# A change to a kernel

A Trainium2 kernel in raw Bass. Each change is traced through the code before it is run; then its result is given, and at the end why.

## The inputs

From the reference program:

~~~python
kernel_name = 'mk_seq_preln_d1_jaxref_r8_3b8beb'
~~~

The reference program's inputs, by name, type and shape:

~~~text
L0_attn_x: float32 [2, 1024, 512]
L0_attn_wq: float32 [4096, 512]
L0_attn_wk: float32 [1024, 512]
L0_attn_wv: float32 [1024, 512]
L0_attn_wo: float32 [512, 4096]
L0_ffn_gate_q: int32 [1792, 512]
L0_ffn_gate_absmax: float32 [14336]
L0_ffn_up_q: int32 [1792, 512]
L0_ffn_up_absmax: float32 [14336]
L0_ffn_down_q: int32 [512, 1792]
L0_ffn_down_absmax: float32 [14336]
~~~

## The kernel

This version passes the check below. Parts that the changes do not touch are left out, as marked.

~~~python
from contextlib import ExitStack
import concourse.bass as bass
import concourse.mybir as mybir
import numpy as np
F32 = mybir.dt.float32
F32R = mybir.dt.float32r
I32 = mybir.dt.int32
ALU = mybir.AluOpType
ACT = mybir.ActivationFunctionType
AX = mybir.AxisListType
P = 128
BATCH, SEQ, D = 2, 1024, 512
N_KV, GROUP, HD, WINDOW = 8, 4, 128, 64
# ... lines 14 to 17 left out
KC = D // P
STEP = 512
TILES = BATCH * SEQ // P
SEQ_TILES = SEQ // P
ITS = BATCH * N_KV
STEPS = 2 * ITS
BLOCKS = STEP // QBLOCK
BANKS = BLOCKS // 2
MT = M_FFN // P
PAIRS = MT // 2
CH = 256
NF_CHUNKS = 3 * D // CH
NF_PER_STEP = NF_CHUNKS // 2
NF_ITS = MT
V_AT, K_AT, Q_AT = 0, KC * HD, 2 * KC * HD
QKV_COLS = Q_AT + KC * GROUP * HD
WO_COLS = GROUP * D
NF_LINES = [
# ... lines 36 to 43 left out
]
def times(i, c, per, off):
# ... lines 46 to 51 stand in the diff
        w_ffn = nc.dram_tensor("w_ffn_dram", (MT, P, 3 * D), F32).ap()
        sems = {}
        def sem(name):
            if name not in sems:
                sems[name] = ctx.enter_context(nc.semaphore(name))
            return sems[name]
        def sb(stack, name, shape, dt=F32):
            return stack.enter_context(nc.sbuf_tensor(name, shape, dt))
        resid = sb(ctx, "resid", [P, TILES, D])
        ident = sb(ctx, "ident", [P, P])
        stats = sb(ctx, "stats", [P, TILES, 6])
        meanvar = sb(ctx, "meanvar", [P, TILES, 2])
# ... lines 64 to 69 stand in the diff
            qkv_hi = sb(att, "qkv_hi", [P, QKV_COLS], F32R)
# ... lines 71 to 77 stand in the diff
            vwin_hi = sb(att, "vwin_hi", [P, BLOCKS, HD], F32R)
            vwin_lo = sb(att, "vwin_lo", [P, BLOCKS, HD], F32R)
            masked_s = sb(att, "masked_s", [P, 2, 4, P])
            probs = sb(att, "probs", [P, 2, 4, P])
            pT_hi = sb(att, "pT_hi", [P, 2, 2, 2 * P], F32R)
            pT_lo = sb(att, "pT_lo", [P, 2, 2, 2 * P], F32R)
            oT_hi = sb(att, "oT_hi", [P, GROUP, STEP], F32R)
            oT_lo = sb(att, "oT_lo", [P, GROUP, STEP], F32R)
            mask = sb(att, "mask", [P, 2, P])
            rowmax = sb(att, "rowmax", [P, 2, 4])
# ... lines 88 to 107 stand in the diff
        def o_slot(oT, j):
            return oT[:, :, 2 * QBLOCK * j:2 * QBLOCK * (j + 1)].rearrange("p h (b q) -> p b h q", b=2)
        def o_psum(j):
            return ps_o[j % 2][:].rearrange("p (b h q) -> p b h q", b=2, h=GROUP)
# ... lines 112 to 124 stand in the diff
                sp.dma_start(w_raw[:, 0:WO_COLS], w_o[g]).then_inc(sem("raw_loaded"), 16)
            def nf_place(i, it, m):
                col = m * CH
                return (bass.ds(it if i is None else i + it, 1), slice(col, col + CH))
            def nf_load(i, it, m):
                tile, cols = nf_place(i, it, m)
                if i is not None or it or m >= 2:
                    sp.wait_ge(sem("nf_lines_done"), times(i, 2 * it, NF_PER_STEP, m - 1))
                    sp.wait_ge(sem("nf_dequantised"), times(i, 2 * it, NF_PER_STEP, m - 1))
# ... lines 134 to 136 left out
                for half in range(2):
                    sp.dma_start(nf_am[64 * half:64 * half + 64, m % 2, :],
                                 absmax[tile, half, cols].broadcast_to([64, CH])).then_inc(loaded, 16)
            def nf_store(i, it, m):
                tile, cols = nf_place(i, it, m)
                sp.wait_ge(sem("nf_dequantised"), times(i, 2 * it, NF_PER_STEP, m + 1))
                sp.dma_start(w_ffn[tile, :, cols].rearrange("o p c -> (o p) c"),
                             nf_line[:, m % 2, 0, :]).then_inc(sem(f"nf_stored{m % 2}"), 16)
            def iteration(i, it, g, next_g, nf):
# ... lines 146 to 150 left out
                for m in range(1, NF_CHUNKS) if nf else ():
                    nf_load(i, it, m)
                    if m == NF_CHUNKS - 1 and next_g is not None:
                        load_qkv(i, it + 1, next_g)
# ... lines 155 to 164 stand in the diff
            iteration(None, N_KV - 1, N_KV - 1, 0, True)
            with sp.Fori(0, NF_ITS - N_KV) as i:
                iteration(i, N_KV, group(i, 0), group(i, 1), True)
            nf_store(None, NF_ITS - 1, NF_CHUNKS - 1)
            iteration(None, NF_ITS, NF_ITS - N_KV, NF_ITS - N_KV + 1, False)
# ... lines 170 to 181 stand in the diff
                sp.dma_start(out[t * P:(t + 1) * P, :], resid[:, t, :]).then_inc(sem("stored"), 16)
            sp.wait_ge(sem("stored"), 16 * TILES)
        @block.gpsimd
        def _(pool):
            pool.memset(ident[:], 0.0).then_inc(sem("ident_zero"), 1)
# ... lines 187 to 206 left out
            pool.memset(mask[:, 0, 0:WINDOW], MASKED).then_inc(sem("mask_ready"), 1)
            def waits_end():
# ... lines 209 to 215 stand in the diff
                for k in range(at, to):
                    cols = slice(512 * k, 512 * k + 512)
                    if k == at:
                        waits_end()
                    pool.tensor_scalar(qkv_hi[:, cols], w_raw[:, cols], 1.0, 0.0, ALU.mult, ALU.add
                                       ).then_inc(sem("qkv_rounded"), 1)
                    pool.wait_ge(sem("qkv_rounded"), times(i, 2 * it, last // 2, k + 1))
                    pool.tensor_tensor(qkv_lo[:, cols], w_raw[:, cols], qkv_hi[:, cols].bitcast(F32),
                                       ALU.subtract).then_inc(sem("qkv_split"), 1)
            def split_wo(i, it):
                pool.wait_ge(sem("raw_loaded"), times(i, 2 * it, 16, 32))
# ... lines 227 to 229 left out
                for k in range(GROUP):
# ... lines 231 to 234 left out
                    pool.tensor_tensor(wo_lo[:, k, :], raw, wo_hi[:, k, :].bitcast(F32),
                                       ALU.subtract).then_inc(sem("wo_split"), 1)
            def nf_lines(i, it, m):
# ... lines 238 to 242 left out
                L = [nf_line[:, m % 2, j, :] for j in range(8)]
                pool.tensor_scalar(L[3], q, 1.0, -7.0, ALU.mult, ALU.add).then_inc(sem("nf_shifted"), 1)
# ... lines 245 to 247 left out
                for j in (0, 1, 2, 4, 5, 6):
                    shift, slope, intercept = NF_LINES[j]
                    last = pool.tensor_scalar(L[j], {0: q, 7: L[3], 8: L[7]}[shift], slope, intercept,
                                              ALU.mult, ALU.add)
                last.then_inc(sem("nf_six_lines"), 1)
                pool.wait_ge(sem("nf_six_lines"), times(i, 2 * it, NF_PER_STEP, m + 1))
                waits_end()
                for j in (3, 7):
                    _, slope, intercept = NF_LINES[j]
                    last = pool.tensor_scalar(L[j], L[j], slope, intercept, ALU.mult, ALU.add)
                last.then_inc(sem("nf_lines_done"), 1)
            def normalise(i, c, j):
                pool.wait_ge(sem("rsum_ready"), times(i, c, 4, j + 1))
                p = probs[:, j % 2]
                pool.tensor_tensor(p, p, rsum[:, j % 2, :, None].broadcast_to([P, 4, P]),
                                   ALU.mult).then_inc(sem("normalised"), 1)
            def iteration(i, it, nf, next_nf, last=False):
# ... lines 265 to 274 left out
                if not last:
                    split_qkv(i, it + 1, 0, 2)
                for j in range(BANKS):
                    normalise(i, c + 1, j)
                    if not last:
# ... lines 280 to 286 stand in the diff
                iteration(i, 1, True, True)
# ... lines 288 to 294 stand in the diff
                for a, (t, m) in enumerate((t, m) for t in range(2) for m in kinds):
                    raw = wf_raw[:, t, m, :]
                    pool.tensor_scalar(wf_hi[:, t, m, :], raw, 1.0, 0.0, ALU.mult, ALU.add
                                       ).then_inc(sem(name + "_rounded"), 1)
                    pool.wait_ge(sem(name + "_rounded"), (off * n + a + 1) if i is None else i * n + (off * n + a + 1))
                    pool.tensor_tensor(wf_lo[:, t, m, :], raw, wf_hi[:, t, m, :].bitcast(F32),
                                       ALU.subtract).then_inc(sem(name + "_split"), 1)
            def wf_down(i, off):
                split_wf(i, off, (2,), "down")
            def round_h(i, off):
                for n in range(8):
                    tb, t = n // 2, n % 2
                    pool.wait_ge(sem("h_ready"), (8 * off + n + 1) if i is None else i * 8 + (8 * off + n + 1))
                    waits_end()
                    pool.tensor_scalar(hT_hi[:, t, STEP * tb:STEP * tb + STEP], h_full[:, t, :],
                                       1.0, None, ALU.mult).then_inc(sem("h_rounded"), 1)
# ... lines 311 to 313 left out
            with pool.Fori(0, PAIRS - 1) as i:
                round_h(i, 0)
                pool.wait_ge(sem("wf_loaded"), i * 16 + 32)
                pool.wait_ge(sem("up_ready"), i * 8 + 8)
                split_wf(i, 1, (0, 1), "gateup")
                pool.wait_ge(sem("down_ready"), i * TILES + TILES)
# ... lines 320 to 322 left out
        def _(act):
            def copy(out_, in_):
                return act.activation(out_, in_, ACT.Copy)
            def stds(t0, t1, n):
                act.wait_ge(sem("var_ready"), n)
# ... lines 328 to 339 stand in the diff
                else:
                    act.wait_ge(sem("pad_zero"), 1)
                ps = ps_r[0]
                if u == 0:
                    copy(vT[:, 1, 0:WINDOW], ps[:, STEP - WINDOW:STEP])
                copy(vT[:, u, WINDOW:], ps[:]).then_inc(sem("v_copied"), 1)
                act.wait_ge(sem("proj_ready"), times(i, c, 6, 2))
                if not first:
                    act.wait_ge(sem("score_ready"), times(i, c, 4, 0))
                ps = ps_r[1]
# ... lines 350 to 355 stand in the diff
                        "p (b q) -> p b q", b=BLOCKS)).then_inc(sem("qk_copied"), 1)
                    k = h
                    if k >= 2:
                        continue
                    act.wait_ge(sem("vwin_ready"), times(i, c, 2, k + 1))
                    if not first:
# ... lines 362 to 367 stand in the diff
                        act.wait_ge(sem("pT_ready"), times(i, c, 4, j - 1))
                    for t in range(4):
                        last = act.activation(probs[:, j % 2, t, :], masked_s[:, j % 2, t, :], ACT.Exp,
                                              bias=negmax[:, j % 2, t:t + 1], scale=SCALE,
                                              accum_out=rowsum[:, j % 2, t:t + 1])
                    last.then_inc(sem("exp_done"), 1)
# ... lines 374 to 388 left out
                pT(1)
                exps(3)
# ... lines 391 to 426 stand in the diff
                dve.bn_stats(stats[:, t, :], resid[:, t, :]).then_inc(sem("stats_ready"), 1)
                dve.wait_ge(sem("stats_ready"), n + 1)
                dve.bn_aggr(meanvar[:, t, :], stats[:, t, :]).then_inc(sem("var_ready"), 1)
# ... lines 430 to 447 stand in the diff
                L = [nf_line[:, m % 2, j, :] for j in range(8)]
# ... lines 449 to 453 left out
            def nf_combine(i, it, m):
                L = [nf_line[:, m % 2, j, :] for j in range(8)]
# ... lines 456 to 459 left out
                dve.tensor_tensor(L[3], L[1], L[5], ALU.add).then_inc(sem("nf_coded"), 1)
# ... lines 461 to 468 stand in the diff
                    rest(vwin_lo[:, w, :], ps_p[k][:].rearrange("p (w d) -> p w d", w=4),
                         vwin_hi[:, w, :]).then_inc(sem("vwin_split"), 1)
                def softmax(j):
                    dve.wait_ge(sem("score_ready"), times(i, c, 4, j + 1))
                    if not first or j >= 2:
                        dve.wait_ge(sem("exp_done"), times(i, c, 4, j - 1))
                    m = mask[:, 0:2] if u == 0 and j == 0 else mask[:, 1:2].broadcast_to([P, 2, P])
                    s = masked_s[:, j % 2]
                    dve.tensor_tensor(s.rearrange("p (b g) k -> p b g k", b=2),
                                      ps_s[j % 2][:].rearrange("p (b g k) -> p b g k", b=2, g=2),
                                      m[:, :, None, :].broadcast_to([P, 2, 2, P]),
                                      ALU.add).then_inc(sem("masked"), 1)
                    dve.wait_ge(sem("masked"), times(i, c, 4, j + 1))
# ... lines 482 to 485 left out
                def recip(j):
                    dve.wait_ge(sem("exp_done"), times(i, c, 4, j + 1))
# ... lines 488 to 497 left out
                def add_out(k):
                    if not first:
                        residual(i, c, k)
# ... lines 501 to 506 stand in the diff
                vwin(1)
# ... lines 508 to 524 left out
                oT(0)
# ... lines 526 to 609 stand in the diff
                n = 3 * len(parts)
                a = 0
                for (s_hi, s_lo), (m_hi, m_lo) in parts:
                    for s, m in ((s_hi, m_hi), (s_hi, m_lo), (s_lo, m_hi)):
# ... lines 614 to 626 stand in the diff
                    a = at + k * width + cols
                    return w[:, a:a + HD]
                product(ps_r[bank][:], [
                    ((part(qkv_hi, k), part(qkv_lo, k)), (xnT_hi[:, k, toks], xnT_lo[:, k, toks]))
                    for k in range(KC)]).then_inc(sem("proj_ready"), 1)
            def values_of(i, c):
                if c % 2 == 0:
                    pe.wait_ge(sem("qkv_split"), times(i, c, 3, 1))
                if i is not None or c >= 2:
                    pe.wait_ge(sem("out_added"), times(i, c - 2, 4, 3))
                project(i, c, V_AT, HD, 0, 0)
            def keys_of(i, c):
                if i is not None or c >= 2:
                    pe.wait_ge(sem("out_added"), times(i, c - 2, 4, 4))
# ... lines 641 to 648 stand in the diff
                    for w in range(4):
                        b = 4 * k + w
# ... lines 651 to 656 stand in the diff
                        if u == 0:
                            pe.wait_ge(sem("qkv_split"), times(i, c, 3, 6))
                    else:
                        pe.wait_ge(sem("qk_copied"), times(i, c, 5, h))
# ... lines 661 to 666 stand in the diff
                    for b in range(2):
                        keys = slice(QBLOCK * (2 * j + b), QBLOCK * (2 * j + b) + 2 * WINDOW)
                        at = (2 * b + g) * P
                        last = pe.matmul(ps_s[j % 2][:, at:at + P],
                                         qT[:, g, 2 * j + b].rearrange("p h q -> p (h q)"),
                                         kT[:, u, keys], start=True, stop=True)
                    if g == 1:
                        last.then_inc(sem("score_ready"), 1)
                def probs_T(j):
# ... lines 676 to 680 left out
                    for t in range(4):
                        last = pe.transpose(ps_p[j % 2][:, t * P:t * P + P], probs[:, j % 2, t, :], ident[:])
                    last.then_inc(sem("pT_ready"), 1)
                def values(j):
# ... lines 685 to 688 left out
                    for b in range(2):
                        last = product(ps_o[j % 2][:, b * 2 * P:(b + 1) * 2 * P], [
                            ((vwin_hi[:, 2 * j + b, :], vwin_lo[:, 2 * j + b, :]),
                             (pT_hi[:, j % 2, b, :], pT_lo[:, j % 2, b, :]))])
                    last.then_inc(sem("pv_ready"), 1)
# ... lines 694 to 696 left out
                pe.wait_ge(sem("qk_copied"), times(i, c, 5, 3))
                scores(0, 0)
                scores(1, 0)
                pe.wait_ge(sem("qk_copied"), times(i, c, 5, 5))
# ... lines 701 to 711 left out
                values(0)
# ... lines 713 to 723 stand in the diff
                pe.wait_ge(sem("oT_split"), times(i, c - 1, 4, k + 1))
                if k == 0:
                    pe.wait_ge(sem("wo_split"), times(i, (c - 1) // 2 * 2, 2, 4))
                if k < 2:
                    if c < STEPS:
                        pe.wait_ge(sem("qk_copied"), times(i, c, 5, 4 + k))
                    else:
                        pe.wait_ge(sem("out_added"), times(i, c - 2, 4, 3 + k))
                else:
                    pe.wait_ge(sem("out_added"), times(i, c - 1, 4, k - 1))
# ... lines 734 to 792 stand in the diff
    import concourse.bacc as bacc
    from concourse.bass_utils import run_bass_kernel_spmd
    def by_chunk(w, rows, cols):
        return w.reshape(rows // P, P, cols).transpose(1, 0, 2).reshape(P, -1)
# ... lines 797 to 799 left out
    w_qkv = np.stack([np.concatenate([by_chunk(wv[g * HD:(g + 1) * HD].T, D, HD),
# ... lines 801 to 823 left out
~~~

## The check

Each version is built for the chip and then run in the instruction-level simulator with its race detector on. The run must end, and the outputs must be finite and agree with the reference within bounds. A version can fail by a data race, a semaphore race, a deadlock, NaN or inf, wrong values, a read of memory that it has not written, or a refusal by the build. The simulator fills memory that was never written with NaN and refuses most reads of bytes that still belong to an earlier tile.

## Change 1, to the kernel above

~~~diff
--- before.py
+++ after.py
@@ -46,6 +46,8 @@
     const = c * per + off
     assert const >= 0
     return const if i is None else i * (2 * per) + const
+def of_pair(i, p, per, off):
+    return per * p + off if i is None else i * per + (per * p + off)
 def build(nc, x, w_qkv, w_o, codes, absmax, out):
     ctx = ExitStack()
     with ctx:
@@ -64,6 +66,15 @@
         std = sb(ctx, "std", [P, TILES])
         rstd = sb(ctx, "rstd", [P, TILES])
         eps = sb(ctx, "eps", [P, 1])
+        xn = sb(ctx, "xn", [P, 2, D])
+        w_raw = sb(ctx, "w_raw", [P, QKV_COLS])
+        wf_raw = w_raw[:].rearrange("p (t m d) -> p t m d", t=2, m=3)
+        with ExitStack() as nf4:
+            nf_q = sb(nf4, "nf_q", [P, 2, CH], I32)
+            nf_am = sb(nf4, "nf_am", [P, 2, CH])
+            nf_line = sb(nf4, "nf_line", [P, 2, 8, CH])
+        wf_hi = sb(ctx, "wf_hi", [P, 2, 3, D], F32R)
+        wf_lo = sb(ctx, "wf_lo", [P, 2, 3, D], F32R)
         with ExitStack() as att:
             xnT_hi = sb(att, "xnT_hi", [P, KC, SEQ], F32R)
             xnT_lo = sb(att, "xnT_lo", [P, KC, SEQ], F32R)
@@ -71,7 +82,6 @@
             qkv_lo = sb(att, "qkv_lo", [P, QKV_COLS], F32R)
             wo_hi = sb(att, "wo_hi", [P, GROUP, D], F32R)
             wo_lo = sb(att, "wo_lo", [P, GROUP, D], F32R)
-            w_raw = sb(att, "w_raw", [P, QKV_COLS])
             qT = sb(att, "qT", [P, GROUP // 2, BLOCKS, 2, QBLOCK])
             kT = sb(att, "kT", [P, 2, WINDOW + STEP])
             vT = sb(att, "vT", [P, 2, WINDOW + STEP])
@@ -88,20 +98,13 @@
             negmax = sb(att, "negmax", [P, 2, 4])
             rowsum = sb(att, "rowsum", [P, 2, 4])
             rsum = sb(att, "rsum", [P, 2, 4])
-            nf_q = sb(att, "nf_q", [P, 2, CH], I32)
-            nf_am = sb(att, "nf_am", [P, 2, CH])
-            nf_line = sb(att, "nf_line", [P, 2, 8, CH])
         with ExitStack() as ffn:
-            x2T_hi = sb(ffn, "x2T_hi", [P, KC, TILES * P], F32R)
-            x2T_lo = sb(ffn, "x2T_lo", [P, KC, TILES * P], F32R)
-            wf_hi = sb(ffn, "wf_hi", [P, 2, 3, D], F32R)
-            wf_lo = sb(ffn, "wf_lo", [P, 2, 3, D], F32R)
-            wf_raw = sb(ffn, "wf_raw", [P, 2, 3, D])
+            x2T = [[sb(ffn, f"x2T{b}_{part}", [P, KC, SEQ], F32R) for part in ("hi", "lo")]
+                   for b in range(BATCH)]
             hT_hi = sb(ffn, "hT_hi", [P, 2, TILES * P], F32R)
             hT_lo = sb(ffn, "hT_lo", [P, 2, TILES * P], F32R)
             silu_g = sb(ffn, "silu_g", [P, 2, STEP])
             h_full = sb(ffn, "h_full", [P, 2, STEP])
-            xn2 = sb(ffn, "xn2", [P, 2, D])
         def bank_pair(name):
             return [ctx.enter_context(nc.psum_tensor(f"{name}{k}", [P, STEP], F32)) for k in range(2)]
         ps_r, ps_s, ps_p, ps_o = (bank_pair(n) for n in ("ps_r", "ps_s", "ps_p", "ps_o"))
@@ -112,13 +115,12 @@
         block = ctx.enter_context(nc.Block())
         @block.sync
         def _(sp):
-            def load_x(c):
-                sp.dma_start(resid[:, 4 * c:4 * c + 4, :],
-                             x[4 * P * c:4 * P * (c + 1), :].rearrange("(t p) d -> p t d", p=P)
-                             ).then_inc(sem(f"x_loaded{c}"), 16)
+            def load_x(t0, t1):
+                sp.dma_start(resid[:, t0:t1, :],
+                             x[P * t0:P * t1, :].rearrange("(t p) d -> p t d", p=P)
+                             ).then_inc(sem(f"x_loaded{t0}"), 16)
             def load_qkv(i, it, g):
-                if i is not None or it:
-                    sp.wait_ge(sem("wo_split"), times(i, 2 * it, 2, 0))
+                sp.wait_ge(sem("wo_split"), times(i, 2 * it, 2, 0))
                 sp.dma_start(w_raw[:], w_qkv[g]).then_inc(sem("raw_loaded"), 16)
             def load_wo(i, it, g):
                 sp.wait_ge(sem("qkv_split"), times(i, 2 * it, 3, 6))
@@ -155,10 +157,12 @@
                     nf_store(i, it, m - 1)
                 if not nf and next_g is not None:
                     load_qkv(i, it + 1, next_g)
-            load_x(0)
-            load_qkv(None, 0, 0)
-            for c in range(1, TILES // 4):
-                load_x(c)
+            for t in range(4):
+                load_x(t, t + 1)
+            sp.dma_start(w_raw[:, 0:Q_AT], w_qkv[0, :, 0:Q_AT]).then_inc(sem("first_vk_loaded"), 16)
+            load_x(4, 8)
+            sp.dma_start(w_raw[:, Q_AT:], w_qkv[0, :, Q_AT:]).then_inc(sem("raw_loaded"), 16)
+            load_x(8, 16)
             iteration(None, 0, 0, 1, True)
             with sp.Fori(0, N_KV - 2) as i:
                 iteration(i, 1, group(i, 1), group(i, 2), True)
@@ -170,12 +174,12 @@
             iteration(None, NF_ITS + 1, N_KV - 1, None, False)
             for k in range(2):
                 sp.wait_ge(sem(f"nf_stored{k}"), 16 * MT * NF_CHUNKS // 2)
-            sp.wait_ge(sem("out_added"), 4 * STEPS)
+            sp.wait_ge(sem("wo_split"), 4 * ITS)
             for i in range(PAIRS):
                 if i:
                     sp.wait_ge(sem("gateup_split"), i * 4)
                     sp.wait_ge(sem("down_split"), i * 2)
-                sp.dma_start(wf_raw[:], w_ffn[2 * i:2 * i + 2].rearrange(
+                sp.dma_start(wf_raw, w_ffn[2 * i:2 * i + 2].rearrange(
                     "t p (m d) -> p t m d", m=3)).then_inc(sem("wf_loaded"), 16)
             for t in range(TILES):
                 sp.wait_ge(sem("down_added"), TILES * (PAIRS - 1) + t + 1)
@@ -209,7 +213,9 @@
                 pool.sem_inc(sem("pool_waits"), 1)
             def split_qkv(i, it, at, to):
                 last = QKV_COLS // 512
-                if at == 0:
+                if i is None and it == 0:
+                    pool.wait_ge(sem("raw_loaded" if at else "first_vk_loaded"), 16)
+                elif at == 0:
                     pool.wait_ge(sem("raw_loaded"), times(i, 2 * it, 16, 16))
                     if i is not None or it > 0:
                         pool.wait_ge(sem("proj_ready"), times(i, 2 * it, 6, 0))
@@ -280,7 +286,8 @@
                         split_qkv(i, it + 1, j + 2, j + 3)
                 if next_nf:
                     nf_lines(i, it + 1, 0)
-            split_qkv(None, 0, 0, QKV_COLS // 512)
+            split_qkv(None, 0, 0, 2)
+            split_qkv(None, 0, 2, QKV_COLS // 512)
             nf_lines(None, 0, 0)
             iteration(None, 0, True, True)
             with pool.Fori(0, NF_ITS - 2) as i:
@@ -288,7 +295,6 @@
             iteration(None, NF_ITS - 1, True, False)
             iteration(None, NF_ITS, False, False)
             iteration(None, NF_ITS + 1, False, False, last=True)
-            pool.wait_ge(sem("out_added"), 4 * STEPS)
             def split_wf(i, off, kinds, name):
                 n = 2 * len(kinds)
                 waits_end()
@@ -328,12 +334,19 @@
                 act.wait_ge(sem("eps_ready"), 1)
                 act.activation(std[:, t0:t1], meanvar[:, t0:t1, 1], ACT.Sqrt, bias=eps[:, 0:1]
                                ).then_inc(sem("std_ready"), 1)
-            def norm_hi(t, n, hi, at):
+            def norm_hi(n, hi, ps, at):
                 act.wait_ge(sem("xnT_ready"), n + 1)
                 copy(hi[:, :, at * P:at * P + P],
-                     ps_r[n % 2][:].rearrange("p (k t) -> p k t", k=KC)).then_inc(sem("xnT_rounded"), 1)
-            def step(i, c, first=False):
+                     ps[n % 2][:].rearrange("p (k t) -> p k t", k=KC)).then_inc(sem("xnT_rounded"), 1)
+            def norm1_hi(t):
+                norm_hi(t, xnT_hi, ps_s, t % SEQ_TILES)
+            def norm2_hi(t):
+                norm_hi(TILES + t, x2T[t // SEQ_TILES][0], ps_s if t < 4 else ps_r, t % SEQ_TILES)
+            def step(i, c, first=False, extra={}):
                 u = c % 2
+                def point(name):
+                    for f, t in extra.get(name, ()):
+                        f(t)
                 act.wait_ge(sem("proj_ready"), times(i, c, 6, 1))
                 if not first:
                     act.wait_ge(sem("vwin_ready"), times(i, c, 2, 0))
@@ -350,6 +363,7 @@
                 if u == 0:
                     copy(kT[:, 1, 0:WINDOW], ps[:, STEP - WINDOW:STEP])
                 copy(kT[:, u, WINDOW:], ps[:]).then_inc(sem("qk_copied"), 1)
+                point("keys")
                 for h in range(GROUP):
                     act.wait_ge(sem("proj_ready"), times(i, c, 6, 3 + h))
                     copy(qT[:, h // 2, :, h % 2, :], ps_r[h % 2][:].rearrange(
@@ -362,6 +376,7 @@
                         act.wait_ge(sem("pv_ready"), times(i, c, 4, 0))
                     copy(vwin_hi[:, 4 * k:4 * k + 4, :], ps_p[k][:].rearrange("p (w d) -> p w d", w=4)
                          ).then_inc(sem("vwin_rounded"), 1)
+                    point(f"query{h}")
                 def exps(j):
                     act.wait_ge(sem("negmax_ready"), times(i, c, 4, j + 1))
                     if not first or j >= 2:
@@ -391,36 +406,64 @@
                 oT(0)
                 pT(2)
                 oT(1)
+                point("out3")
                 pT(3)
                 oT(2)
+                point("values2")
                 oT(3)
-            stds(0, SEQ_TILES, SEQ_TILES)
-            for t in range(SEQ_TILES):
-                norm_hi(t, t, xnT_hi, t)
+                point("values3")
+            def boundary(t):
+                return {"out3": [(norm1_hi, t)], "values2": [(norm1_hi, t + 1)],
+                        "values3": [(norm1_hi, t + 2), (norm1_hi, t + 3)]}, second_half(t)
+            def second_half(t):
+                return {"keys": [(norm1_hi, t + 4), (norm1_hi, t + 5)],
+                        "query0": [(norm1_hi, t + 6), (norm1_hi, t + 7)]}
+            stds(0, 4, 4)
+            for t in range(4):
+                norm1_hi(t)
+            stds(4, SEQ_TILES, SEQ_TILES)
+            step(None, 0, True, second_half(0))
             stds(SEQ_TILES, TILES, TILES)
-            step(None, 0, True)
             step(None, 1)
-            with act.Fori(0, N_KV - 1) as i:
+            with act.Fori(0, N_KV - 2) as i:
                 step(i, 2)
                 step(i, 3)
-            act.wait_ge(sem("proj_ready"), 6 * STEPS // 2)
-            for t in range(SEQ_TILES, TILES):
-                norm_hi(t, t, xnT_hi, t - SEQ_TILES)
-            with act.Fori(0, N_KV) as i:
-                step(i, 2 * N_KV)
-                step(i, 2 * N_KV + 1)
-            act.wait_ge(sem("out_added"), 4 * STEPS)
-            for q in range(4):
-                stds(4 * q, 4 * q + 4, TILES + 4 * q + 4)
-                for t in range(4 * q, 4 * q + 4):
-                    norm_hi(t, TILES + t, x2T_hi, t)
-            with act.Fori(0, PAIRS) as i:
+            step(None, 2 * N_KV - 2)
+            before, after = boundary(SEQ_TILES)
+            step(None, 2 * N_KV - 1, extra=before)
+            step(None, 2 * N_KV, extra=after)
+            step(None, 2 * N_KV + 1)
+            with act.Fori(0, NF_ITS - N_KV - 1) as i:
+                step(i, 2 * N_KV + 2)
+                step(i, 2 * N_KV + 3)
+            stds(0, SEQ_TILES, TILES + SEQ_TILES)
+            for c in range(2 * NF_ITS, STEPS - 1):
+                step(None, c)
+            step(None, STEPS - 1, extra={"values2": [(norm2_hi, 0)], "values3": [(norm2_hi, 1)]})
+            stds(SEQ_TILES, SEQ_TILES + 4, TILES + SEQ_TILES + 4)
+            norm2_hi(2)
+            norm2_hi(3)
+            def silu(i, p, n):
+                act.wait_ge(sem("gate_ready"), of_pair(i, p, 8, n + 1))
+                if n >= 2:
+                    act.wait_ge(sem("h_ready"), of_pair(i, p, 8, n - 1))
+                act.activation(silu_g[:, n % 2, :], ps_s[n % 2][:], ACT.Silu
+                               ).then_inc(sem("silu_ready"), 1)
+            for tb in range(4):
+                t = 4 * tb + 4
+                silu(None, 0, 2 * tb)
+                if tb == 1:
+                    stds(12, 16, 2 * TILES)
+                if tb < 3:
+                    norm2_hi(t)
+                    norm2_hi(t + 1)
+                silu(None, 0, 2 * tb + 1)
+                if tb < 3:
+                    norm2_hi(t + 2)
+                    norm2_hi(t + 3)
+            with act.Fori(0, PAIRS - 1) as i:
                 for n in range(8):
-                    act.wait_ge(sem("gate_ready"), i * 8 + (n + 1))
-                    if n >= 2:
-                        act.wait_ge(sem("h_ready"), i * 8 + (n - 1))
-                    act.activation(silu_g[:, n % 2, :], ps_s[n % 2][:], ACT.Silu
-                                   ).then_inc(sem("silu_ready"), 1)
+                    silu(i, 1, n)
         @block.vector
         def _(dve):
             def variances(t, n):
@@ -430,18 +473,27 @@
             def rstds(t0, t1, n):
                 dve.wait_ge(sem("std_ready"), n)
                 dve.reciprocal(rstd[:, t0:t1], std[:, t0:t1]).then_inc(sem("rstd_ready"), 1)
-            def normalise(t, n, xn, r):
+            def normalise(t, n, r):
                 dve.wait_ge(sem("rstd_ready"), r)
                 if n >= 2:
                     dve.wait_ge(sem("xnT_ready"), n - 1)
-                dve.tensor_scalar(xn, resid[:, t, :], meanvar[:, t, 0:1], rstd[:, t:t + 1],
+                dve.tensor_scalar(xn[:, n % 2, :], resid[:, t, :], meanvar[:, t, 0:1], rstd[:, t:t + 1],
                                   ALU.subtract, ALU.mult).then_inc(sem("xn_ready"), 1)
-            def norm_lo(n, hi, lo, at):
+            def norm_lo(n, lo, hi, ps, at):
                 dve.wait_ge(sem("xnT_rounded"), n + 1)
                 cols = slice(at * P, at * P + P)
-                dve.tensor_tensor(lo[:, :, cols], ps_r[n % 2][:].rearrange("p (k t) -> p k t", k=KC),
+                dve.tensor_tensor(lo[:, :, cols], ps[n % 2][:].rearrange("p (k t) -> p k t", k=KC),
                                   hi[:, :, cols].bitcast(F32), ALU.subtract
                                   ).then_inc(sem("xnT_split"), 1)
+            def normalise1(t):
+                normalise(t, t, min(t // 4, 2) + 1)
+            def norm1_lo(t):
+                norm_lo(t, xnT_lo, xnT_hi, ps_s, t % SEQ_TILES)
+            def normalise2(t):
+                normalise(t, TILES + t, 3 + max(t // 4, 1))
+            def norm2_lo(t):
+                hi, lo = x2T[t // SEQ_TILES]
+                norm_lo(TILES + t, lo, hi, ps_s if t < 4 else ps_r, t % SEQ_TILES)
             def rest(lo, ps, hi):
                 return dve.tensor_tensor(lo, ps, hi.bitcast(F32), ALU.subtract)
             def nf_least(i, it, m):
@@ -461,8 +513,11 @@
                 dve.wait_ge(sem("nf_coded"), times(i, 2 * it, NF_PER_STEP, m + 1))
                 dve.tensor_tensor(L[0], L[3], nf_am[:, m % 2, :], ALU.mult
                                   ).then_inc(sem("nf_dequantised"), 1)
-            def step(i, c, nf, first=False):
+            def step(i, c, nf, first=False, extra={}):
                 u = c % 2
+                def point(name):
+                    for f, t in extra.get(name, ()):
+                        f(t)
                 def vwin(k):
                     dve.wait_ge(sem("vwin_rounded"), times(i, c, 2, k + 1))
                     w = slice(4 * k, 4 * k + 4)
@@ -501,6 +556,7 @@
                 def nf_part(k):
                     if nf:
                         (nf_combine if k % 2 else nf_least)(i, c // 2, u * NF_PER_STEP + k // 2)
+                point("start")
                 nf_part(0)
                 nf_part(1)
                 vwin(0)
@@ -526,84 +582,130 @@
                 pT(2)
                 oT(1)
                 add_out(3)
+                point("out3")
                 pT(3)
                 oT(2)
+                point("values2")
                 oT(3)
+                point("values3")
             def residual(i, c, k):
                 dve.wait_ge(sem("out_ready"), times(i, c - 1, 4, k + 1))
                 u = (c - 1) % 2
                 seq = 0 if c - 1 < STEPS // 2 else SEQ_TILES
                 r = resid[:, seq + 4 * u + k, :]
                 dve.tensor_tensor(r, ps_r[k % 2][:], r, ALU.add).then_inc(sem("out_added"), 1)
+            def second_half(t):
+                return {"start": [(norm1_lo, t + 4), (norm1_lo, t + 5), (normalise1, t + 6),
+                                  (normalise1, t + 7), (norm1_lo, t + 6), (norm1_lo, t + 7)]}
             dve.memset(eps[:], EPS).then_inc(sem("eps_ready"), 1)
-            for t in range(SEQ_TILES):
-                dve.wait_ge(sem(f"x_loaded{t // 4}"), 16)
+            for t in range(4):
+                dve.wait_ge(sem(f"x_loaded{t}"), 16)
                 variances(t, t)
-            rstds(0, SEQ_TILES, 1)
-            for t in range(SEQ_TILES):
-                normalise(t, t, masked_s[:, t % 2].rearrange("p a b -> p (a b)"), 1)
+            rstds(0, 4, 1)
+            for t in range(4):
+                normalise1(t)
                 if t:
-                    norm_lo(t - 1, xnT_hi, xnT_lo, t - 1)
-            norm_lo(SEQ_TILES - 1, xnT_hi, xnT_lo, SEQ_TILES - 1)
+                    norm1_lo(t - 1)
+            norm1_lo(3)
+            dve.wait_ge(sem("x_loaded4"), 16)
+            for t in range(4, SEQ_TILES):
+                variances(t, t)
+            rstds(4, SEQ_TILES, 2)
+            normalise1(4)
+            normalise1(5)
+            step(None, 0, True, True, second_half(0))
+            dve.wait_ge(sem("x_loaded8"), 16)
             for t in range(SEQ_TILES, TILES):
-                dve.wait_ge(sem(f"x_loaded{t // 4}"), 16)
                 variances(t, t)
-            rstds(SEQ_TILES, TILES, 2)
-            dve.wait_ge(sem("mask_ready"), 1)
-            step(None, 0, True, first=True)
             step(None, 1, True)
-            with dve.Fori(0, N_KV - 1) as i:
+            rstds(SEQ_TILES, TILES, 3)
+            with dve.Fori(0, N_KV - 2) as i:
                 step(i, 2, True)
                 step(i, 3, True)
-            dve.wait_ge(sem("exp_done"), 4 * STEPS // 2)
-            for t in range(SEQ_TILES, TILES):
-                normalise(t, t, masked_s[:, t % 2].rearrange("p a b -> p (a b)"), 2)
-                if t > SEQ_TILES:
-                    norm_lo(t - 1, xnT_hi, xnT_lo, t - 1 - SEQ_TILES)
-            norm_lo(TILES - 1, xnT_hi, xnT_lo, SEQ_TILES - 1)
-            step(None, 2 * N_KV, True)
+            step(None, 2 * N_KV - 2, True)
+            t = SEQ_TILES
+            step(None, 2 * N_KV - 1, True, extra={
+                "start": [(normalise1, t), (normalise1, t + 1)],
+                "out3": [(norm1_lo, t), (normalise1, t + 2)],
+                "values2": [(norm1_lo, t + 1), (normalise1, t + 3)],
+                "values3": [(norm1_lo, t + 2), (norm1_lo, t + 3), (normalise1, t + 4), (normalise1, t + 5)]})
+            step(None, 2 * N_KV, True, extra=second_half(t))
             step(None, 2 * N_KV + 1, True)
             with dve.Fori(0, NF_ITS - N_KV - 1) as i:
                 step(i, 2 * N_KV + 2, True)
                 step(i, 2 * N_KV + 3, True)
-            with dve.Fori(0, ITS - NF_ITS) as i:
-                step(i, 2 * NF_ITS, False)
-                step(i, 2 * NF_ITS + 1, False)
-            for k in range(4):
-                residual(None, STEPS, k)
-            for q in range(4):
-                for t in range(4 * q, 4 * q + 4):
-                    dve.wait_ge(sem("out_added"), 4 * STEPS)
+            dve.wait_ge(sem("out_added"), 4 * STEPS // 2)
+            for t in range(SEQ_TILES):
+                variances(t, TILES + t)
+            step(None, 2 * NF_ITS, False)
+            rstds(0, SEQ_TILES, 4)
+            for c in range(2 * NF_ITS + 1, STEPS - 1):
+                step(None, c, False)
+            step(None, STEPS - 1, False, extra={
+                "start": [(normalise2, 0), (normalise2, 1)],
+                "values2": [(norm2_lo, 0), (normalise2, 2)],
+                "values3": [(norm2_lo, 1), (normalise2, 3)]})
+            def second_variances(t0, count):
+                dve.wait_ge(sem("out_added"), count)
+                for t in range(t0, t0 + 4):
                     variances(t, TILES + t)
-                rstds(4 * q, 4 * q + 4, 3 + q)
-                for t in range(4 * q, 4 * q + 4):
-                    normalise(t, TILES + t, xn2[:, t % 2, :], 3 + q)
-                    if t:
-                        norm_lo(TILES + t - 1, x2T_hi, x2T_lo, t - 1)
-            norm_lo(2 * TILES - 1, x2T_hi, x2T_lo, TILES - 1)
-            with dve.Fori(0, PAIRS) as i:
-                def inner(n):
-                    dve.wait_ge(sem("up_ready"), i * 8 + (n + 1))
-                    dve.wait_ge(sem("silu_ready"), i * 8 + (n + 1))
-                    if n >= 2:
-                        dve.wait_ge(sem("h_split"), i * 8 + (n - 1))
-                    dve.tensor_tensor(h_full[:, n % 2, :], ps_p[n % 2][:], silu_g[:, n % 2, :], ALU.mult
-                                      ).then_inc(sem("h_ready"), 1)
-                def inner_lo(n):
-                    cols = slice(STEP * (n // 2), STEP * (n // 2) + STEP)
-                    dve.wait_ge(sem("h_rounded"), i * 8 + (n + 1))
-                    dve.tensor_tensor(hT_lo[:, n % 2, cols], h_full[:, n % 2, :],
-                                      hT_hi[:, n % 2, cols].bitcast(F32), ALU.subtract
-                                      ).then_inc(sem("h_split"), 1)
-                for n in range(8):
-                    inner(n)
-                    if n:
-                        inner_lo(n - 1)
-                inner_lo(7)
+            second_variances(SEQ_TILES, 4 * (STEPS - 1))
+            residual(None, STEPS, 0)
+            residual(None, STEPS, 1)
+            norm2_lo(2)
+            norm2_lo(3)
+            normalise2(4)
+            normalise2(5)
+            residual(None, STEPS, 2)
+            residual(None, STEPS, 3)
+            rstds(SEQ_TILES, SEQ_TILES + 4, 5)
+            second_variances(SEQ_TILES + 4, 4 * STEPS)
+            def inner(i, p, n):
+                dve.wait_ge(sem("up_ready"), of_pair(i, p, 8, n + 1))
+                dve.wait_ge(sem("silu_ready"), of_pair(i, p, 8, n + 1))
+                if n >= 2:
+                    dve.wait_ge(sem("h_split"), of_pair(i, p, 8, n - 1))
+                dve.tensor_tensor(h_full[:, n % 2, :], ps_p[n % 2][:], silu_g[:, n % 2, :], ALU.mult
+                                  ).then_inc(sem("h_ready"), 1)
+            def inner_lo(i, p, n):
+                cols = slice(STEP * (n // 2), STEP * (n // 2) + STEP)
+                dve.wait_ge(sem("h_rounded"), of_pair(i, p, 8, n + 1))
+                dve.tensor_tensor(hT_lo[:, n % 2, cols], h_full[:, n % 2, :],
+                                  hT_hi[:, n % 2, cols].bitcast(F32), ALU.subtract
+                                  ).then_inc(sem("h_split"), 1)
+            def down(i, p):
                 for t in range(TILES):
-                    dve.wait_ge(sem("down_ready"), i * TILES + (t + 1))
+                    dve.wait_ge(sem("down_ready"), of_pair(i, p, TILES, t + 1))
                     r = resid[:, t, :]
                     dve.tensor_tensor(r, ps_o[t % 2][:], r, ALU.add).then_inc(sem("down_added"), 1)
+            for tb in range(4):
+                t = 4 * tb + 4
+                if tb < 3:
+                    norm2_lo(t)
+                    normalise2(t + 2)
+                inner(None, 0, 2 * tb)
+                if tb < 3:
+                    norm2_lo(t + 1)
+                    normalise2(t + 3)
+                inner_lo(None, 0, 2 * tb)
+                if tb < 3:
+                    norm2_lo(t + 2)
+                    norm2_lo(t + 3)
+                if tb == 1:
+                    rstds(12, 16, 6)
+                if tb < 2:
+                    normalise2(t + 4)
+                    normalise2(t + 5)
+                inner(None, 0, 2 * tb + 1)
+                inner_lo(None, 0, 2 * tb + 1)
+            down(None, 0)
+            with dve.Fori(0, PAIRS - 1) as i:
+                for n in range(8):
+                    inner(i, 1, n)
+                    if n:
+                        inner_lo(i, 1, n - 1)
+                inner_lo(i, 1, 7)
+                down(i, 1)
         @block.tensor
         def _(pe):
             def product(ps, parts):
@@ -614,13 +716,21 @@
                         last = pe.matmul(ps, s, m, start=(a == 0), stop=(a == n - 1))
                         a += 1
                 return last
-            def transposes(n, xn):
+            def transposes(n, ps):
                 pe.wait_ge(sem("xn_ready"), n + 1)
                 if n >= 2:
                     pe.wait_ge(sem("xnT_split"), n - 1)
                 for k in range(KC):
-                    last = pe.transpose(ps_r[n % 2][:, k * P:k * P + P], xn[:, k * P:k * P + P], ident[:])
+                    last = pe.transpose(ps[n % 2][:, k * P:k * P + P], xn[:, n % 2, k * P:k * P + P], ident[:])
                 last.then_inc(sem("xnT_ready"), 1)
+            def tile1(t):
+                if t in (SEQ_TILES, SEQ_TILES + 1):
+                    pe.wait_ge(sem("masked"), 4 * STEPS // 2 - 1 + t % 2)
+                transposes(t, ps_s)
+            def tile2(t):
+                if t < 2:
+                    pe.wait_ge(sem("masked"), 4 * STEPS - 1 + t)
+                transposes(TILES + t, ps_s if t < 4 else ps_r)
             def project(i, c, at, width, cols, bank):
                 toks = slice(STEP * (c % 2), STEP * (c % 2) + STEP)
                 def part(w, k):
@@ -641,8 +751,11 @@
                 if c % 2 == 0:
                     pe.wait_ge(sem("qkv_split"), times(i, c, 3, 2))
                 project(i, c, K_AT, HD, 0, 1)
-            def step(i, c, first=False, ahead=True):
+            def step(i, c, first=False, ahead=True, extra={}):
                 u = c % 2
+                def point(name):
+                    for f, t in extra.get(name, ()):
+                        f(t)
                 def windows(k):
                     if not first:
                         pe.wait_ge(sem("pT_split"), times(i, c, 4, k - 1))
@@ -651,6 +764,7 @@
                         last = pe.transpose(ps_p[k][:, w * HD:w * HD + HD],
                                             vT[:, u, QBLOCK * b:QBLOCK * b + 2 * WINDOW], ident[:])
                     last.then_inc(sem("vwin_ready"), 1)
+                point("keys")
                 for h in range(GROUP):
                     if h == 0:
                         pe.wait_ge(sem("v_copied"), times(i, c, 1, 1))
@@ -661,6 +775,7 @@
                     project(i, c, Q_AT, GROUP * HD, h * HD, h % 2)
                     if h < 2:
                         windows(h)
+                        point(f"query{h}")
                 def scores(j, g):
                     if g == 0 and (not first or j >= 2):
                         pe.wait_ge(sem("masked"), times(i, c, 4, j - 1))
@@ -713,11 +828,14 @@
                 probs_T(2)
                 values(1)
                 out_tile(3)
+                point("out3")
                 probs_T(3)
                 values(2)
+                point("values2")
                 if ahead:
                     values_of(i, c + 1)
                 values(3)
+                point("values3")
                 if ahead:
                     keys_of(i, c + 1)
             def outputs(i, c, k):
@@ -734,59 +852,79 @@
                 t = slice(k * P, k * P + P)
                 product(ps_r[k % 2][:], [((oT_hi[:, h, t], oT_lo[:, h, t]), (wo_hi[:, h, :], wo_lo[:, h, :]))
                                          for h in range(GROUP)]).then_inc(sem("out_ready"), 1)
+            def second_half(t):
+                return {"keys": [(tile1, t + 4), (tile1, t + 5)], "query0": [(tile1, t + 6), (tile1, t + 7)]}
+            def first_values_keys(c, tiles):
+                pe.wait_ge(sem("xnT_split"), tiles)
+                values_of(None, c)
+                keys_of(None, c)
             pe.wait_ge(sem("ident_ready"), 1)
-            for t in range(SEQ_TILES):
-                transposes(t, masked_s[:, t % 2].rearrange("p a b -> p (a b)"))
-            pe.wait_ge(sem("xnT_split"), SEQ_TILES)
-            values_of(None, 0)
-            keys_of(None, 0)
-            step(None, 0, True)
+            for t in range(4):
+                tile1(t)
+            first_values_keys(0, 4)
+            step(None, 0, True, extra=second_half(0))
             step(None, 1)
             with pe.Fori(0, N_KV - 2) as i:
                 step(i, 2)
                 step(i, 3)
             step(None, 2 * N_KV - 2)
-            step(None, 2 * N_KV - 1, ahead=False)
-            pe.wait_ge(sem("out_added"), 4 * (STEPS // 2 - 1))
-            for t in range(SEQ_TILES, TILES):
-                transposes(t, masked_s[:, t % 2].rearrange("p a b -> p (a b)"))
-            pe.wait_ge(sem("xnT_split"), TILES)
-            values_of(None, 2 * N_KV)
-            keys_of(None, 2 * N_KV)
-            with pe.Fori(0, N_KV - 1) as i:
-                step(i, 2 * N_KV)
-                step(i, 2 * N_KV + 1)
+            t = SEQ_TILES
+            step(None, 2 * N_KV - 1, ahead=False, extra={
+                "out3": [(tile1, t)], "values2": [(tile1, t + 1)],
+                "values3": [(tile1, t + 2), (tile1, t + 3)]})
+            first_values_keys(2 * N_KV, t + 4)
+            step(None, 2 * N_KV, extra=second_half(t))
+            step(None, 2 * N_KV + 1)
+            with pe.Fori(0, N_KV - 2) as i:
+                step(i, 2 * N_KV + 2)
+                step(i, 2 * N_KV + 3)
             step(None, STEPS - 2)
-            step(None, STEPS - 1, ahead=False)
-            for k in range(4):
-                outputs(None, STEPS, k)
-            pe.wait_ge(sem("out_added"), 4 * STEPS)
-            for t in range(TILES):
-                transposes(TILES + t, xn2[:, t % 2, :])
-            with pe.Fori(0, PAIRS) as i:
-                pe.wait_ge(sem("gateup_split"), i * 4 + 4)
-                for tb in range(4):
-                    toks = slice(STEP * tb, STEP * tb + STEP)
-                    pe.wait_ge(sem("xnT_split"), TILES + 4 * tb + 4)
-                    for t in range(2):
-                        n = 2 * tb + t
-                        for m, ps, ready, free in ((0, ps_s, "gate_ready", "silu_ready"),
-                                                   (1, ps_p, "up_ready", "h_ready")):
-                            if n >= 2:
-                                pe.wait_ge(sem(free), i * 8 + (n - 1))
-                            product(ps[n % 2][:], [
-                                ((wf_hi[:, t, m, k * P:k * P + P], wf_lo[:, t, m, k * P:k * P + P]),
-                                 (x2T_hi[:, k, toks], x2T_lo[:, k, toks])) for k in range(KC)]
-                                ).then_inc(sem(ready), 1)
-                pe.wait_ge(sem("down_split"), i * 2 + 2)
+            step(None, STEPS - 1, ahead=False, extra={"values2": [(tile2, 0)], "values3": [(tile2, 1)]})
+            outputs(None, STEPS, 0)
+            outputs(None, STEPS, 1)
+            tile2(2)
+            tile2(3)
+            outputs(None, STEPS, 2)
+            outputs(None, STEPS, 3)
+            def gate_up(i, p, tb, t, m):
+                n = 2 * tb + t
+                toks = slice(STEP * (tb % 2), STEP * (tb % 2) + STEP)
+                x_hi, x_lo = x2T[tb // 2]
+                ps, ready, free = ((ps_s, "gate_ready", "silu_ready"), (ps_p, "up_ready", "h_ready"))[m]
+                if n >= 2:
+                    pe.wait_ge(sem(free), of_pair(i, p, 8, n - 1))
+                product(ps[n % 2][:], [
+                    ((wf_hi[:, t, m, k * P:k * P + P], wf_lo[:, t, m, k * P:k * P + P]),
+                     (x_hi[:, k, toks], x_lo[:, k, toks])) for k in range(KC)]).then_inc(sem(ready), 1)
+            def down(i, p):
+                pe.wait_ge(sem("down_split"), of_pair(i, p, 2, 2))
                 for t in range(TILES):
-                    pe.wait_ge(sem("h_split"), i * 8 + 2 * (t // 4) + 2)
+                    pe.wait_ge(sem("h_split"), of_pair(i, p, 8, 2 * (t // 4) + 2))
                     if t >= 2:
-                        pe.wait_ge(sem("down_added"), i * TILES + (t - 1))
+                        pe.wait_ge(sem("down_added"), of_pair(i, p, TILES, t - 1))
                     tt = slice(t * P, t * P + P)
                     product(ps_o[t % 2][:], [
                         ((hT_hi[:, a, tt], hT_lo[:, a, tt]), (wf_hi[:, a, 2, :], wf_lo[:, a, 2, :]))
                         for a in range(2)]).then_inc(sem("down_ready"), 1)
+            pe.wait_ge(sem("gateup_split"), 4)
+            for tb in range(4):
+                pe.wait_ge(sem("xnT_split"), TILES + 4 * tb + 4)
+                for t in range(2):
+                    for m in range(2):
+                        if tb < 3 and (t, m) != (0, 0):
+                            for k in {(0, 1): (4,), (1, 0): (5,), (1, 1): (6, 7)}[t, m]:
+                                if tb == 0 and k < 6:
+                                    pe.wait_ge(sem("out_added"), 4 * STEPS - 1 + k % 2)
+                                tile2(4 * tb + k)
+                        gate_up(None, 0, tb, t, m)
+            down(None, 0)
+            with pe.Fori(0, PAIRS - 1) as i:
+                pe.wait_ge(sem("gateup_split"), i * 4 + 8)
+                for tb in range(4):
+                    for t in range(2):
+                        for m in range(2):
+                            gate_up(i, 1, tb, t, m)
+                down(i, 1)
 def group(i, off):
     return i + off
 def kernel(**inputs):
~~~

### Trace

1. The diff in order.
- `of_pair` adds a count helper.
- The buffer hunks move `w_raw` to `ctx`, alias `wf_raw` onto it, place `wf_hi`/`wf_lo` over the closed `nf4` stack, add `xn`, and split `x2T` per batch.
- SP loads x by tile groups and the first weights in two DMAs (`first_vk_loaded`, `raw_loaded`), and waits `wo_split` at 4*ITS before the FFN loads.
- Pool splits the first weights in two calls and loses the `out_added` wait.
- ACT, DVE and PE move parts of both norms into steps through `point(...)`. Transposes go to `ps_s`, or `ps_r` for second-norm tiles 4 and up. DVE loses its `mask_ready` wait.
- The first FFN pair is peeled on ACT, DVE and PE.

2. Space, in bytes per partition.
- `ctx` holds 32768+512+384+128+64+64+32 (small ones), `xn` 4096, `w_raw` 12288 and wf 24576 (nf4 is 20480, smaller): 74912.
- `att` holds xnT 32768, qkv 24576, wo 16384, qT 8192, kT/vT 9216, vwin 8192, masked_s 4096, probs 4096, pT 8192, oT 16384, mask 1024 and 128 for the four small ones: 133248.
- The sum is 208160 against 212992, the roughly 208 KiB that the Trainium skill's SBUF page gives as usable. `ffn` at 104 KiB is smaller. It fits.

3. Does `wf_hi` overwrite live nf data? Pool writes it after `wf_loaded`, which SP issues after `nf_stored0/1` reach their totals. The last nf_line reads are thus over, and nf_q/nf_am were consumed before `nf_dequantised`. `w_raw` is reloaded after `wo_split` 64, the last Pool read. Closed.

4. First weights: Q_AT = 2*4*128 = 1024. `split_qkv(None,0,0,2)` covers columns 0:1024 after `first_vk_loaded` 16. The next call covers 1024:3072 after `raw_loaded` 16. Later counts of `raw_loaded` are unchanged. Closed.

5. The removed `mask_ready` wait: DVE first reads `mask` in softmax(0), after `score_ready` 1. PE got there through `qkv_split` 6, incremented by Pool after the mask memset in its queue. Each Q7 core works in order and completion joins all eight, so the later completion covers the memset. Closed.

6. Norm counts: `std_ready` increments are tiles 0-3 (1), 4-7 (2), 8-15 (3), second 0-7 (4), 8-11 (5), 12-15 (6). `normalise1` asks for 1, 2, 3; `normalise2` for 4, 5, 6, and DVE waits `std_ready` with those same numbers. Loops: ACT steps are 0, 1, 2..13, 14, 15, 16, 17, then 5 trips 18..27, then 28..31. PE reaches 29 in its loop and then runs 30, 31. Both cover all 32.

7. `xn` reuse: tile n goes into slot n%2 after `xnT_ready` n-1, the transpose of tile n-2. The transpose of n waits `xnT_split` n-1, so tile n-2 is out of the bank. That protects one transpose from another only. What protects `ps_s` when scores take it over after transposes?

8. Step 0, PE order: point keys gives tile1(4), tile1(5); then h=0: wait `v_copied`, `qkv_split` 6, project, windows(0), point query0: tile1(6) into `ps_s[0]`, tile1(7) into `ps_s[1]`. tile1(6) waits `xn_ready` 7 and `xnT_split` 5; tile1(7) waits `xn_ready` 8 and `xnT_split` 6. Then h=1, 2, 3 wait `qk_copied` 1, 2, 3 and project into `ps_r`. windows(1) has no wait because first is True. Then comes `qk_copied` 3 and scores(0,0), whose only own wait is `if g == 0 and (not first or j >= 2)`: false. It writes `ps_s[0]`.

9. Who still reads `ps_s[0]`? ACT's norm1_hi(6) reads it in point query0, before the h=1 copy that makes `qk_copied` 3, so ACT is ordered. DVE's norm1_lo(6) reads it after `xnT_rounded` 7 and increments `xnT_split` to 7. The scores need `xnT_split` 7 there, and 8 for `ps_s[1]` in scores(1,0).

10. Can another path supply it? The last DVE event PE has observed is `xn_ready` 8 / `xnT_split` 6. In DVE's start list, normalise1(6), normalise1(7) precede norm1_lo(6), norm1_lo(7), so `xn_ready` 8 says nothing of them. ACT waits `proj_ready` between norm1_hi(7) and its h=1 copy and, after that copy, `vwin_ready`, both from PE; its `pv_ready` wait is skipped under first, and is PE's anyway. Pool's `qkv_split` 6 depends on DMA and Pool only. Lines 694 to 696 are left out; they are not changed, and out_tile has to be defined somewhere unseen. No printed line orders norm1_lo(6) before scores(0,0). In time, PE has the h=3 projection between, but that is duration, not an order.

11. Step 16 repeats it. tile1(14) uses `ps_s[0]`. scores(0,0) waits `masked` times(None,16,4,-1) = 63, which DVE reached in step 15, before norm1_lo(14) in the start of step 16. windows(0), windows(1) wait `pT_split` 63 and 64, also step 15. The same hole stands for `ps_s[1]` with `masked` 64.

12. Opposite handover: tile1(8), tile1(9) wait `masked` 63, 64, and tile2(0), tile2(1) wait 127, 128, the last score reads. Those are guarded. gate_up(0) into `ps_s` follows `xnT_split` 20. tile2(4), tile2(5) on `ps_r` wait `out_added` 127, 128. The second half of xnT is read by values_of(1) after values(2), whose probabilities come through DVE's later pT splits, so it is ordered.

13. ffn over att: x2T[0] lies on xnT, written after tile2(0), which follows step 31's projections. x2T[1] covers qkv and wo_hi, written after tile2(8), past all outputs. hT over wo_lo/qT/kT/vT/vwin, and silu_g/h_full over vwin_lo/masked_s/probs, follow `gate_ready`/`up_ready`, after PE's last outputs. Closed.

14. Deadlock at step 15: DVE's start needs only `xnT_ready` 7 and 8 from other engines; the chain tile1(8), hi, lo runs in matching point order on the three engines. No cycle.

15. Weighing: counts, space and overlays hold. What remains is the `ps_s` handover from the norm1_lo reads to the first scores, in step 0 and again in step 16: a PE write and a DVE read on the same bank and partitions with no semaphore between. The PSUM page makes that a bank conflict if they overlap. The forecast is that the race detector reports it in step 0; the doubt is only whether it judges by order or by overlap in time.

Verdict before the run: it fails with a data race (chance of passing: 27 in 100).

### Result

The version failed with a data race.

~~~text
PsumBankConflict: PSUM bank conflict (core 0): PE WRITE(ps_s0) and the earlier DVE READ(ps_s0) both use PSUM bank 2, partitions 0-31, and nothing orders them: the earlier instruction is DVE instruction #34 and engine PE is only synchronized with DVE instructions through #33.
Prior Instruction I-2711 : DVE TensorTensor wait:S[xnT_rounded]>=7 out=[dt.float32r@xnT_lo_set+768:[[4096, 128], [1024, 4], [1, 128]]] in=[dt.float32@ps_s0_set:[[512, 128], [1, 512]], dt.float32@xnT_hi_set+768:[[4096, 128], [1024, 4], [1, 128]]] op=AluOpType.subtract  update:S[xnT_split]++1
Current Instruction I-4693 :  PE Matmult wait:S[qk_copied]>=3 out=[dt.float32@ps_s0_set:[[512, 128], [1, 128]]] in=[dt.float32@kT_set:[[1152, 128], [1, 128]], dt.float32@qT_set:[[2048, 128], [1, 128]]] start_tensor_calc=True stop_tensor_calc=True tile_size=(128, 128) tile_position=(0, 0) 
~~~

## Trying a fix

Step 9 found it, and step 11 its twin in step 16. DVE #34, waiting `xnT_rounded` 7 and reading `xnT_hi` at 768 = 6*128, is `norm1_lo(6)`; the Matmult waiting `qk_copied` 3 is `scores(0,0)`. PE needs `xnT_split` 8 before step 0's scores, 16 before step 16's.

~~~diff
--- before.py
+++ after.py
@@ -854,5 +854,8 @@
                                          for h in range(GROUP)]).then_inc(sem("out_ready"), 1)
             def second_half(t):
-                return {"keys": [(tile1, t + 4), (tile1, t + 5)], "query0": [(tile1, t + 6), (tile1, t + 7)]}
+                def all_split(tiles):
+                    pe.wait_ge(sem("xnT_split"), tiles)
+                return {"keys": [(tile1, t + 4), (tile1, t + 5)], "query0": [(tile1, t + 6), (tile1, t + 7)],
+                        "query1": [(all_split, t + 8)]}
             def first_values_keys(c, tiles):
                 pe.wait_ge(sem("xnT_split"), tiles)
~~~

PE's `query1` point precedes every score of steps 0 and 16, so counts 8 and 16 put both banks' DVE reads, and the ACT reads before them, ahead of the writes. DVE's `start` list needs only `query0` transposes and ACT copies already fed by PE, so no cycle appears. No space changes, and the next `xnT_split` increment follows a later transpose. The doubt is a second fault, in the peeled FFN or behind left-out lines. Chance of passing: 77 in 100.

The patched version passed the check.

The pass confirms the patched order as a whole: 8 in step 0 and 16 in step 16, though no run tested the step 16 wait alone; the patched version was not run on a chip. It cures the fault. `scores(0,0)` needs only 7. The h=2 and h=3 projections, which write `ps_r`, are now also ordered after the last `norm1_lo` reads, which the fault did not require. The forecast's "needs only `query0` transposes" is false: `normalise1(t + 6)` waits for `xnT_ready` at `t + 5`, which comes from `tile1(t + 4)` at the `keys` point. That point also precedes `query1`, so there is still no cycle.

## Why change 1 failed

That PE and DVE must not use one bank and quadrant at the same time comes from the Trainium skill's PSUM page; that nothing orders these two instructions comes from the message. Before the change the transposes went to `ps_r`, and PE waited for `xnT_split` at `SEQ_TILES`, later at `TILES`, before projecting into it.

On a chip only an overlap in time harms. In the failing version the projections for h=1 to 3 stand between the `query0` transposes and the scores, but only h=3 is ordered after ACT's copies of tiles 6 and 7, and nothing guarantees that DVE's reads have ended when the scores begin (not run).

The trace in hindsight. The forecast was right, and steps 8 to 10 decided it. The result settles step 15's doubt: the checker judges by order. It also shows that the left-out lines named in step 10 supplied no order in step 0. Step 12's claim that later pT splits order `values_of` rests on the left-out waits of `values`; in the patched version PE's wait for 8 orders the second half of xnT for step 1 in any case. Step 2's size of `vwin_hi` and `vwin_lo` rests on the left-out `QBLOCK`; that of `qT` does not, since `BLOCKS` times `QBLOCK` is `STEP`. The second place, step 16 in step 11, was not reached by the failing run; that it lacked an order is read from the printed lines, and the left-out lines 694 to 696 were not seen. The patched version guards it with `xnT_split` 16.

To carry over. When transposes move to a PSUM bank pair with another user, check at each handover that the next user's first access is ordered, directly or through other waits, after the last access by every other engine, here DVE's subtraction as well as ACT's copy; a wait between transposes does not cover the next user.
